# A change to a kernel

A Trainium2 kernel in Tile for eight cores. Each change is traced through the code before it is run; then its result is given, and at the end why.

## The inputs

From the reference program:

~~~python
kernel_name = 'mk_seq_postln_d1_jaxref_r4_d14bf5'
~~~

The reference program's inputs, by name, type and shape, before any split over the cores:

~~~text
L0_attn_x: bfloat16 [2, 4096, 256]
L0_attn_Wq: bfloat16 [256, 256]
L0_attn_bq: bfloat16 [256]
L0_attn_Wk: bfloat16 [256, 256]
L0_attn_bk: bfloat16 [256]
L0_attn_Wv: bfloat16 [256, 256]
L0_attn_bv: bfloat16 [256]
L0_attn_Wo: bfloat16 [256, 256]
L0_attn_bo: bfloat16 [256]
L0_ffn_W_r: bfloat16 [256, 256]
L0_ffn_W_k: bfloat16 [256, 256]
L0_ffn_W_v: bfloat16 [256, 256]
L0_ffn_mu_r: bfloat16 [256]
L0_ffn_mu_k: bfloat16 [256]
~~~

## The kernel

This version passes the check below. Parts that the changes do not touch are left out, as marked.

~~~python
import contextlib
import concourse.bass as bass
from concourse import mybir
from concourse.masks import make_identity
F32 = mybir.dt.float32
BF16 = mybir.dt.bfloat16
F16 = mybir.dt.float16
I32 = mybir.dt.int32
U16 = mybir.dt.uint16
ALU = mybir.AluOpType
ACTF = mybir.ActivationFunctionType
AX = mybir.AxisListType
PSUM = bass.MemoryType.PSUM
D, L, DH = 256, 4096, 16
NH = 4
TOK = 1024
NB = 8
# ... lines 18 to 23 stand in the diff
NR = [256, 244, 224, 211, 199, 188, 177, 164, 154, 146, 138, 125, 119, 112, 110, 98,
      93, 83, 76, 69, 62, 55, 47, 44, 38, 33, 28, 24, 20, 15, 14, 10]
PIECES = [(j * 48, min(48, RNK - j * 48)) for j in range(6)]
def input_shard_spec():
    hs = ("core_b", "hbm")
    return {"L0_attn_x": ("core_a", None, None),
            "L0_attn_Wq": (None, hs), "L0_attn_Wk": (None, hs), "L0_attn_Wv": (None, hs),
            "L0_attn_bq": (hs,), "L0_attn_bv": (hs,)}
def kernel(tc, ins, outs):
    nc = tc.nc
    out = outs[0]
    x = ins["L0_attn_x"]
# ... lines 36 to 39 left out
    with es:
        cst = es.enter_context(tc.sbuf_pool(name="cst", bufs=1))
        dram = es.enter_context(tc.tile_pool(name="dram", bufs=1, space=bass.MemoryType.DRAM))
        pre = es.enter_context(tc.sbuf_pool(name="pre", bufs=1))
        main_es = contextlib.ExitStack()
        big = main_es.enter_context(tc.sbuf_pool(name="big", bufs=1))
        wk = main_es.enter_context(tc.sbuf_pool(name="wk", bufs=2))
        idf = cst.tile([128, 128], F32, name="idf")
        make_identity(nc, idf[:])
        idb = cst.tile([128, 128], BF16, name="idb")
        nc.vector.tensor_copy(idb[:], idf[:])
        x_sb = [big.tile([128, KB // 2, D], BF16, name=f"x_sb{t}", tag=f"xs{t}") for t in range(2)]
        xv = x[0].rearrange("(n p) c -> p n c", p=128)
        for i in range(8):
            eng = nc.sync if i % 2 == 0 else nc.scalar
# ... lines 55 to 58 left out
            t = cst.tile([128, 2, 64], BF16, name="w_" + name)
# ... lines 60 to 64 left out
        with nc.allow_non_contiguous_dma(reason="small"):
            for h in range(NH):
                nc.sync.dma_start(out=bqb[32 * h:32 * h + 16, :],
                                    in_=ins["L0_attn_bq"][16 * h:16 * h + 16].rearrange("(p o) -> p o", o=1))
        bvb = cst.tile([128, 64], BF16, name="bvb")
        nc.sync.dma_start(out=bvb[:], in_=ins["L0_attn_bv"][:].partition_broadcast(128))
# ... lines 71 to 73 left out
        onesb = cst.tile([128, 128], BF16, name="onesb")
        nc.vector.memset(onesb[:], 1.0)
# ... lines 76 to 80 left out
        nc.vector.tensor_reduce(out=bl8[:], in_=idf[:].rearrange("p (l d) -> p l d", l=8), axis=AX.X, op=ALU.add)
        bl8b = cst.tile([128, 8], BF16, name="bl8b")
        nc.vector.tensor_copy(bl8b[:], bl8[:])
        kmask = cst.tile([128, 1], F32, name="kmask")
        nc.vector.tensor_reduce(out=kmask[:], in_=bl8[:].rearrange("p (h t) -> p t h", t=2)[:, 1, :], axis=AX.X, op=ALU.add)
        ramp = cst.tile([128, 8, 16], F32, name="ramp")
        nc.gpsimd.iota(ramp[:], [[0, 8], [256, 16]], base=0, channel_multiplier=0, allow_small_or_imprecise_dtypes=True)
        segoff = cst.tile([128, 1], F32, name="segoff")
# ... lines 89 to 114 stand in the diff
        nc.sync.dma_start(out=xl[:], in_=x[0][bass.ds(rloc * TOK, TOK), :].rearrange("(p n) c -> p n c", p=128))
        def load_w(name):
            t = pre.tile([128, 2, D], BF16, name="w_" + name)
            nc.sync.dma_start(out=t[:], in_=ins[name][:].rearrange("(k p) c -> p k c", p=128))
            return t
# ... lines 120 to 122 left out
        nc.sync.dma_start(out=bob[:], in_=ins["L0_attn_bo"][:].partition_broadcast(128))
        mu = pre.tile([128, 2, 2], BF16, name="mu")
        with nc.allow_non_contiguous_dma(reason="small"):
            nc.sync.dma_start(out=mu[:, 0, :], in_=ins["L0_ffn_mu_r"][:].rearrange("(k p) -> p k", p=128))
            nc.sync.dma_start(out=mu[:, 1, :], in_=ins["L0_ffn_mu_k"][:].rearrange("(k p) -> p k", p=128))
        muf = pre.tile([128, 2, 2], F32, name="muf")
        xb = pre.tile([128, NB, D], F32, name="xb")
        KA = [big.tile([128, L], F16, name=f"KA{t}") for t in range(2)]
        for t in range(2):
            nc.vector.memset(KA[t][:].bitcast(I32), 0x3C003C00)
        V = big.tile([128, KB, NH, 32], BF16, name="V")
        nc.vector.memset(V[:].rearrange("p a b c -> p (a b c)").bitcast(F32), 0.0)
        nc.vector.memset(V[:, :, :, 16:17], 1.0)
        psA_es = contextlib.ExitStack()
        psA = psA_es.enter_context(tc.tile_pool(name="psA", bufs=3, space=PSUM))
        psA1 = psA_es.enter_context(tc.tile_pool(name="psA1", bufs=1, space=PSUM))
        xs = cst.tile([128, 2, 4], F32, name="xs")
        for i in range(4):
            for k in range(2):
# ... lines 142 to 147 left out
                else:
                    nc.vector.tensor_scalar(out=xT[:, k, i * 8:(i + 1) * 8, :], in0=ps[:], scalar1=1.0, scalar2=None,
                                            op0=ALU.mult, op1=ALU.add, accum_out=xs[:, k, i:i + 1])
        xbar = cst.tile([128, 2], F32, name="xbar")
        nc.vector.tensor_reduce(out=xbar[:], in_=xs[:], axis=AX.X, op=ALU.add)
        xbm = cst.tile([128, 2], F32, name="xbm")
        nc.vector.tensor_scalar(out=xbm[:], in0=xbar[:], scalar1=1.0 / L, scalar2=None, op0=ALU.mult)
# ... lines 155 to 158 left out
        for k in range(2):
            nc.tensor.matmul(psk[:], WQKf[:, k, :], xbh[:, k, :], start=(k == 0), stop=(k == 1))
        kbar = cst.tile([128, 1], F32, name="kbar")
        nc.vector.tensor_reduce(out=kbar[:], in_=psk[:], axis=AX.X, op=ALU.add, negate=True)
        brow = cst.tile([128, 1], F32, name="brow")
        nc.vector.scalar_tensor_tensor(out=brow[:], in0=kbar[:], scalar=kmask[:], in1=bqb[:], op0=ALU.mult, op1=ALU.add)
        xTf = xT[:].rearrange("p k n c -> p k (n c)")
        nc.vector.memset(G[:, L:L + 8], 0.0)
        G2 = big.tile([128, L], BF16, name="G2")
        nsum = cst.tile([8, 4], F32, name="nsum")
        gh = big.tile([128, L], F16, name="gh")
        gl = big.tile([128, L], F16, name="gl")
        for i in range(4):
            ps = psA.tile([128, 2, 512], F32, name="psg", tag="s")
            for j in range(2):
                o = (i * 2 + j) * 512
                for k in range(2):
                    nc.tensor.matmul(ps[:, j, :], WQKf[:, k, :], xTf[:, k, o:o + 512], start=(k == 0), stop=(k == 1))
            src = ps[:].rearrange("p a b -> p (a b)")
            sl = slice(i * 1024, (i + 1) * 1024)
            nc.scalar.activation(out=G2[:, sl], in_=src, func=ACTF.Square, bias=brow[:])
            nc.vector.tensor_scalar(out=G[:, sl], in0=src, scalar1=brow[:], scalar2=None, op0=ALU.add)
            pn = psA.tile([8, 2, 512], F32, name="psn", tag="s")
            for j in range(2):
                nc.tensor.matmul(pn[:, j, :], bl8b[:], G2[:, i * 1024 + j * 512:i * 1024 + (j + 1) * 512], start=True, stop=True)
            nrm = wk.tile([8, 1024], F32, name="nrm")
            nc.scalar.activation(out=nrm[:], in_=pn[:].rearrange("p a b -> p (a b)"), func=ACTF.Copy, accum_out=nsum[:, i:i + 1])
            nc.sync.dma_start(out=N_dram[:, sl], in_=nrm[:])
        cur = big.tile([128, RNK], F32, name="cur")
        nc.sync.dma_start(out=cur[:], in_=N_dram[:].rearrange("l (s c) -> (l s) c", s=SEG))
        vt = big.tile([128, KB, 64], F32, name="vt", tag="vt")
        for i in range(4):
# ... lines 191 to 194 left out
            nc.scalar.copy(vt[:, i * 8:(i + 1) * 8, :], ps[:])
# ... lines 196 to 199 left out
        nc.tensor.transpose(pk[:], mk[:], idf[:])
# ... lines 201 to 214 left out
        srt = big.tile([128, RNK], F32, name="srt")
        i8 = big.tile([128, RNK], U16, name="i8")
        gidx = big.tile([128, RNK + 16], U16, name="gidx")
        nc.vector.memset(gidx[:, RNK:], 0)
        S16 = big.tile([128, L], F16, name="S16", tag="xs0")
        K16 = big.tile([128, L], F16, name="K16", tag="xs1")
        gp = main_es.enter_context(tc.sbuf_pool(name="gp", bufs=2))
        nxt = 0
        for r in range(RNK // 8):
# ... lines 224 to 226 left out
            if r + 1 < RNK // 8:
                new = wk.tile([128, RNK], F32, name="srtw")
                nc.vector.match_replace(new[:], srt[:, c8], cur[:], -1.0)
                cur = new
            r0, rn = PIECES[nxt]
            if 8 * r + 8 == r0 + rn:
                nxt += 1
                nc.vector.tensor_scalar(out=gidx[:, r0:r0 + rn], in0=i8[:, r0:r0 + rn], scalar1=segoff[:], scalar2=None,
                                        op0=ALU.add)
                n = rn * SEG
                nn = n if n % 6 == 0 else n + 1
                w = (nn + 15) // 16
                Gp = gp.tile([128, 768], F32, name="Gp")
                nc.gpsimd.indirect_copy(Gp[:, 0:nn], G[:, 0:L + 8], gidx[:, r0:r0 + w], True)
                cs = slice(r0 * SEG, (r0 + rn) * SEG)
                nc.gpsimd.tensor_copy(S16[:, cs], Gp[:, 0:n])
                for h in range(NH):
                    nc.sync.dma_start(out=K16[32 * h:32 * h + 16, cs], in_=S16[32 * h + 16:32 * h + 32, cs])
        for i in range(4):
            sl = slice(i * 1024, (i + 1) * 1024)
            nc.gpsimd.tensor_copy(gh[:, sl], G[:, sl])
            nc.gpsimd.tensor_tensor(out=gl[:, sl], in0=G[:, sl], in1=gh[:, sl], op=ALU.subtract)
        for h in range(NH):
            r = 64 * (h % 2)
            for j, s_ in enumerate((gh, gl, gh)):
                nc.sync.dma_start(out=KA[h // 2][r + 16 * j:r + 16 * j + 16, :], in_=s_[32 * h + 16:32 * h + 32, :])
        for i in range(4):
            nc.gpsimd.tensor_tensor(
                out=V[:, i * 8:(i + 1) * 8, :, 0:16],
                in0=vt[:, i * 8:(i + 1) * 8, :].rearrange("p n (h d) -> p n h d", h=NH),
                in1=bvb[:].rearrange("p (h d) -> p h d", h=NH).unsqueeze(1).to_broadcast([128, 8, NH, 16]), op=ALU.add)
        nc.gpsimd.tensor_tensor(out=xb[:], in0=xl[:], in1=bob[:].unsqueeze(1).to_broadcast([128, NB, D]), op=ALU.add)
        code = cst.tile([128, RNK], F32, name="code")
        nc.vector.tensor_scalar(out=code[:], in0=gidx[:, 0:RNK], scalar1=2048.0, scalar2=None, op0=ALU.is_ge)
        cod2 = cst.tile([128, RNK], F16, name="cod2")
        nc.vector.scalar_tensor_tensor(out=cod2[:], in0=gidx[:, 0:RNK], scalar=-2048.0, in1=code[:], op0=ALU.add, op1=ALU.add)
        psA_es.close()
        NCD = 4
        MN = big.tile([128, 32, NCD, NH], F32, name="MN")
        nc.vector.memset(MN[:], 1e30)
        SA = big.tile([128, 32, NH, 3], F32, name="SA")
        nc.vector.memset(SA[:], 0.0)
        with tc.tile_pool(name="psD", bufs=2, space=PSUM) as psD, tc.tile_pool(name="psE", bufs=2, space=PSUM) as psE, \
                tc.sbuf_pool(name="jk", bufs=2) as jk:
# ... lines 271 to 311 left out
            while di < len(dts) or ai < len(ats):
                go_d = di < len(dts) and (ai == len(ats) or td <= ta or (ats[ai][0], ats[ai][2] // 2) not in done)
                if go_d:
                    tk = dts[di]
# ... lines 316 to 319 left out
                else:
                    tk = ats[ai]
# ... lines 322 to 325 left out
        psB = psB_es.enter_context(tc.tile_pool(name="psB", bufs=2, space=PSUM))
# ... lines 327 to 340 left out
        pxn = psB.tile([32, 2, 128], F32, name="pxn", tag="b")
        for v in range(2):
            nc.tensor.transpose(pxn[:, v, :], XN[:, v, :], idf[:])
        rx = cst.tile([32, 2, 8], F32, name="rx")
        nc.vector.tensor_reduce(out=rx[:], in_=pxn[:].rearrange("p v (l s) -> p v l s", l=8), axis=AX.X, op=ALU.max)
        bnd = cst.tile([32, NH], F32, name="bnd")
        rxv = rx[:].rearrange("p v (h t) -> p v t h", t=2)
        nc.vector.tensor_tensor(out=bnd[:], in0=rxv[:, 0, 0], in1=rxv[:, 1, 1], op=ALU.mult)
        d2 = cst.tile([1, NH], F32, name="d2")
        nc.vector.tensor_tensor(out=d2[:], in0=rxv[0:1, 0, 0], in1=rxv[0:1, 0, 1], op=ALU.mult)
        nc.scalar.activation(out=d2[:], in_=d2[:], func=ACTF.Ln, bias=tiny[0:1, :])
        nc.scalar.activation(out=d2[:], in_=d2[:], func=ACTF.Exp, scale=0.5)
        pd2 = psB.tile([128, NH], F32, name="pd2", tag="b")
        nc.tensor.matmul(pd2[:], onesf[0:1, :], d2[:], start=True, stop=True)
        dlt = cst.tile([128, NH], F32, name="dlt")
        nc.vector.tensor_scalar(out=dlt[:], in0=pd2[:], scalar1=0.0011, scalar2=1e-3, op0=ALU.mult, op1=ALU.add)
        mneg = cst.tile([128, NH, 32], F32, name="mneg")
        nc.vector.tensor_reduce(out=mneg[:], in_=MN[:].rearrange("p i c h -> p h i c"), axis=AX.X, op=ALU.min)
        ss = cst.tile([128, NH, 32], F32, name="ss")
        nc.vector.tensor_reduce(out=ss[:], in_=SA[:].rearrange("p i h a -> p h i a"), axis=AX.X, op=ALU.add)
        ssc = cst.tile([128, NH, 32], F32, name="ssc")
        nc.vector.tensor_scalar(out=ssc[:], in0=ss[:], scalar1=1e-18, scalar2=1e18, op0=ALU.max, op1=ALU.min)
        lse = cst.tile([128, NH, 32], F32, name="lse")
        nc.scalar.activation(out=lse[:], in_=ssc[:], func=ACTF.Ln)
        ub = cst.tile([128, NH, 32], F32, name="ub")
        nc.vector.tensor_tensor(out=ub[:], in0=lse[:], in1=MN[:, :, 0, :].rearrange("p i h -> p h i"), op=ALU.subtract)
        ovf = cst.tile([128, NH, 32], F32, name="ovf")
# ... lines 368 to 374 stand in the diff
            nc.tensor.transpose(pt[:], mx[:], idf[:])
            m4 = wk.tile([NH, 1], F32, name="m4")
            nc.vector.tensor_reduce(out=m4[:], in_=pt[:], axis=AX.X, op=ALU.max)
            d4 = wk.tile([NH, NH], F32, name="d4")
            nc.vector.tensor_scalar(out=d4[:], in0=idf[0:NH, 0:NH], scalar1=m4[:], scalar2=None, op0=ALU.mult)
            ph = psB.tile([128, NH], F32, name="ph", tag="b")
# ... lines 381 to 409 stand in the diff
            pa = psB.tile([128, 2, NH, 32], F32, name="pa", tag="b")
            nc.tensor.matmul(pa[:, 0].rearrange("p h i -> p (h i)"), tri[:], Mf, start=True, stop=True)
            nc.tensor.matmul(pa[:, 1].rearrange("p h i -> p (h i)"), onesb[:], Mf, start=True, stop=True)
            tot = wk.tile([128, NH, 32], F32, name="tot")
            nc.vector.tensor_copy(tot[:], pa[:, 1])
            cum = wk.tile([128, NH, 32], F32, name="cum")
            for h in range(NH):
                nc.vector.tensor_tensor_scan(out=cum[:, h, :], data0=onesf[:, 0:32], data1=tot[:, h, :], initial=0.0,
                                             op0=ALU.mult, op1=ALU.add)
            nsel = cst.tile([128, NH], F32, name="nsel")
            nc.vector.tensor_copy(nsel[:], cum[:, :, 31])
            pos = wk.tile([128, NH, 32], F32, name="pos")
            nc.vector.tensor_tensor(out=pos[:], in0=cum[:], in1=tot[:], op=ALU.subtract)
            nc.vector.tensor_tensor(out=pos[:], in0=pa[:, 0], in1=pos[:], op=ALU.add)
            off = wk.tile([128, NH, 32], F32, name="off")
            nc.vector.tensor_scalar(out=off[:], in0=M[:], scalar1=-8192.0, scalar2=8192.0, op0=ALU.mult, op1=ALU.add)
            posi = wk.tile([128, NH * 32], I32, name="posi")
            nc.vector.tensor_tensor(out=posi[:], in0=pos[:].rearrange("p h i -> p (h i)"),
                                    in1=off[:].rearrange("p h i -> p (h i)"), op=ALU.add)
            lo4 = wk.tile([128, NH * 32], I32, name="lo4")
            nc.vector.tensor_scalar(out=lo4[:], in0=posi[:], scalar1=15, scalar2=None, op0=ALU.bitwise_and)
            hi4 = wk.tile([128, NH * 32], I32, name="hi4")
            nc.vector.tensor_scalar(out=hi4[:], in0=posi[:], scalar1=4, scalar2=None, op0=ALU.arith_shift_right)
            lof = wk.tile([128, NH * 32], F16, name="lof")
            nc.vector.tensor_copy(lof[:], lo4[:])
            hif = wk.tile([128, NH * 32], F16, name="hif")
            nc.vector.tensor_copy(hif[:], hi4[:])
            return thr, nsel, lof, hif
        CC = CAP // 16
# ... lines 439 to 445 stand in the diff
                                    in1=io16[:, 0:16].unsqueeze(1).to_broadcast([128, NH * 32, 16]), op=ALU.is_equal)
            nc.vector.tensor_tensor(out=Aoh[:], in0=Aoh[:],
                                    in1=tid[:].rearrange("p h i -> p (h i)").unsqueeze(2).to_broadcast([128, NH * 32, 16]),
                                    op=ALU.mult)
            pl = psB.tile([128, CC], F32, name="pl", tag="b")
            for i in range(32):
                for h in range(NH):
                    nc.tensor.matmul(pl[32 * h:32 * h + 16, :], Aoh[:, h * 32 + i, :], Boh[:, h * 32 + i, :],
                                     start=(i == 0), stop=(i == 31))
            v = wk.tile([128, CC], F32, name="v")
            nc.vector.memset(v[:], 0.0)
            for h in range(NH):
                nc.vector.tensor_copy(v[32 * h:32 * h + 16, :], pl[32 * h:32 * h + 16, :])
            e1 = wk.tile([128, CC], F32, name="e1")
            nc.vector.tensor_scalar(out=e1[:], in0=v[:], scalar1=0.0, scalar2=None, op0=ALU.is_lt)
            e2 = wk.tile([128, CC], F32, name="e2")
            nc.vector.tensor_scalar(out=e2[:], in0=v[:], scalar1=0.0, scalar2=float(L - 2047), op0=ALU.is_equal, op1=ALU.mult)
            tk = wk.tile([128, CC], F32, name="tk")
            nc.vector.scalar_tensor_tensor(out=tk[:], in0=v[:], scalar=2047.0, in1=e1[:], op0=ALU.add, op1=ALU.add)
            nc.vector.tensor_tensor(out=tk[:], in0=tk[:], in1=e2[:], op=ALU.add)
# ... lines 466 to 473 stand in the diff
            with nc.allow_non_contiguous_dma(reason="small"):
# ... lines 475 to 481 stand in the diff
        nc.vector.tensor_scalar(out=FL[:, 4:8], in0=thr[:], scalar1=0.0, scalar2=None, op0=ALU.is_le)
        nc.vector.tensor_scalar(out=FL[:, 8:12], in0=nsel[:], scalar1=CAP + 0.5, scalar2=None, op0=ALU.is_ge)
        thd = cst.tile([128, NH], F32, name="thd")
        nc.vector.tensor_tensor(out=thd[:], in0=thr[:], in1=dlt[:], op=ALU.add)
        gix, LT = make_list(psB, lof, hif, tid)
        psB_es.close()
        def attend(gix, LT, exact):
            at = contextlib.ExitStack()
            with at:
# ... lines 491 to 497 stand in the diff
                qh = sm.tile([128, CAP], F16, name="qh")
# ... lines 499 to 514 stand in the diff
                    nc.tensor.matmul(pc8[:], Wc[:], sq[:], start=True, stop=True)
                    cr = sm.tile([8, CAP], F32, name="cr")
# ... lines 517 to 526 stand in the diff
                    csl = sm.tile([128, NH, 3], F32, name="csl")
                    nc.vector.tensor_copy(csl[:], pct[:].rearrange("p b (h t) -> p t h b", t=2)[:, 0])
                def maxima(t):
                    K, Q = KA[t], QG[t]
                    mc = sm.tile([128, 2, 3, 8], F32, name="mc")
                    for b in range(3):
                        for c in range(8):
# ... lines 534 to 541 stand in the diff
                    nc.vector.tensor_reduce(out=m[:, 2 * t:2 * t + 2, :], in_=mc[:], axis=AX.X, op=ALU.max)
                    if not exact:
                        return
                    mh = sm.tile([128, 2, 3], F16, name="mh")
                    nc.vector.tensor_scalar(out=mh[:], in0=m[:, 2 * t:2 * t + 2, :], scalar1=-1.0, scalar2=None, op0=ALU.mult)
                    mm = sm.tile([128, 2, 2, 3], F32, name="mm")
                    nc.vector.tensor_copy(mm[:, :, 0, :], mh[:])
                    nc.vector.scalar_tensor_tensor(out=mm[:, :, 1, :], in0=m[:, 2 * t:2 * t + 2, :], scalar=-1.0, in1=mh[:],
                                                   op0=ALU.mult, op1=ALU.subtract)
                    pt = pm.tile([12, 128], F32, name="ptm", tag="m")
                    nc.tensor.transpose(pt[:], mm[:].rearrange("p e v b -> p (e v b)"), idf[:])
                    sh = sm.tile([12, 128], F16, name="sh")
                    nc.vector.tensor_copy(sh[:], pt[:])
# ... lines 555 to 569 stand in the diff
                                nc.tensor.matmul(ps[:, e, 0:CAP], K[r:r + 64, k * 128:(k + 1) * 128], Q[r:r + 64, :],
# ... lines 571 to 583 stand in the diff
                    nc.scalar.copy(pvs[:], pv[:])
                    for e in range(2):
                        h = 2 * t + e
                        pr = pm.tile([128, 3, 128], F32, name="pr", tag="m")
                        for b in range(3):
                            nc.tensor.matmul(pr[:, b, :], m[:, h, b:b + 1].to_broadcast([128, 128]), idf[:], start=True, stop=True)
                        rk = sm.tile([128, 3], F32, name="rk")
                        for b in range(3):
                            cmp = sm.tile([128, CAP], BF16, name="cmp")
                            nc.vector.tensor_scalar(out=cmp[:], in0=pr[:].rearrange("p a b -> p (a b)"), scalar1=m[:, h, b:b + 1],
                                                    scalar2=None, op0=ALU.is_gt, op1=ALU.add, accum_out=rk[:, b:b + 1])
                        sel = sm.tile([128, 3], F32, name="sel")
                        nc.vector.tensor_scalar(out=sel[:], in0=rk[:], scalar1=U - 0.5, scalar2=None, op0=ALU.is_lt)
                        pt = pm.tile([128, 3, 32], F32, name="pto", tag="m")
                        for b in range(3):
                            nc.tensor.transpose(pt[:, b, :], pvs[32 * e:32 * e + 32, b * 128:(b + 1) * 128],
                                                idf[32 * e:32 * e + 32, 32 * e:32 * e + 32])
                        rec = sm.tile([128, 3], F32, name="rec")
                        nc.vector.reciprocal(rec[:], pt[:, :, 16])
                        nc.vector.tensor_tensor(out=rec[:], in0=rec[:], in1=sel[:], op=ALU.mult)
                        o = sm.tile([128, 3, 16], BF16, name="o")
# ... lines 605 to 612 stand in the diff
                        for _ in other:
                            pass
                    pv = softmax_pv(t, other)
                    for _ in other:
                        pass
                    finish(t, pv)
                if not exact:
                    ok = sm.tile([128, NH, 3], F32, name="ok")
                    nc.vector.tensor_tensor(out=ok[:], in0=m[:], in1=thd[:].unsqueeze(2).to_broadcast([128, NH, 3]), op=ALU.is_ge)
                    okc = sm.tile([128, NH], F32, name="okc")
                    nc.vector.tensor_reduce(out=okc[:], in_=ok[:], axis=AX.X, op=ALU.add)
                    pok = pm.tile([128, NH], F32, name="pok", tag="m")
                    nc.tensor.matmul(pok[:], onesf[:], okc[:], start=True, stop=True)
                    nc.vector.tensor_scalar(out=FL[:, 12:16], in0=pok[:], scalar1=U - 0.5, scalar2=None, op0=ALU.is_lt)
                    dm = sm.tile([128, NH, 3], F32, name="dm")
                    nc.vector.tensor_tensor(out=dm[:], in0=m[:], in1=csl[:], op=ALU.subtract)
                    nc.vector.tensor_tensor(out=dm[:], in0=dm[:], in1=dm[:], op=ALU.mult)
                    nc.vector.tensor_scalar(out=FL[:, 16:28], in0=dm[:].rearrange("p h b -> p (h b)"), scalar1=160.0 ** 2,
                                            scalar2=None, op0=ALU.is_ge)
                    fs = sm.tile([128, 1], F32, name="fs")
                    nc.vector.tensor_reduce(out=fs[:], in_=FL[:], axis=AX.X, op=ALU.add)
                    pfl = pm.tile([1, 1], F32, name="pfl", tag="m")
# ... lines 635 to 644 stand in the diff
                for j, s_ in enumerate((gh, gh, gl)):
                    nc.sync.dma_start(out=QF[h // 2][r + 16 * j:r + 16 * j + 16, :], in_=s_[32 * h:32 * h + 16, :])
            mcs = big.tile([128, NH, 32, 4], F32, name="mcs")
            with tc.tile_pool(name="psF", bufs=3, space=PSUM) as psF:
                for i in range(32):
                    for h in range(NH):
                        r = 64 * (h % 2)
                        for c in range(4):
                            ps = psF.tile([128, 2, 512], F32, name="psf")
                            for j in range(2):
                                o = c * 1024 + j * 512
                                nc.tensor.matmul(ps[:, j, :], QF[h // 2][r:r + 48, i * 128:(i + 1) * 128],
                                                 KA[h // 2][r:r + 48, o:o + 512], start=True, stop=True)
                            nc.vector.tensor_reduce(out=mcs[:, h, i, c:c + 1], in_=ps[:].rearrange("p a b -> p (a b)"),
                                                    axis=AX.X, op=ALU.max)
            ubx = wk.tile([128, NH, 32], F32, name="ubx")
            nc.vector.tensor_reduce(out=ubx[:], in_=mcs[:], axis=AX.X, op=ALU.max)
            tkn = wk.tile([128, NH, 32], F32, name="tkn")
            nc.gpsimd.iota(tkn[:], [[0, NH], [128, 32]], base=0, channel_multiplier=1, allow_small_or_imprecise_dtypes=True)
            tge = wk.tile([128, NH, 32], F32, name="tge")
            nc.vector.tensor_scalar(out=tge[:], in0=tkn[:], scalar1=2048.0, scalar2=None, op0=ALU.is_ge)
# ... lines 666 to 672 stand in the diff
        late = es.enter_context(tc.sbuf_pool(name="late", bufs=1))
        wk2 = es.enter_context(tc.sbuf_pool(name="wk2", bufs=2))
        psS = es.enter_context(tc.tile_pool(name="psS", bufs=4, space=PSUM))
        psT = es.enter_context(tc.tile_pool(name="psT", bufs=4, space=PSUM))
        def wtrans(w, nm):
            t = late.tile([128, 2, D], BF16, name=nm)
            for k in range(2):
                ps = psS.tile([128, 2, 128], BF16, name="psw", tag="s")
                for m in range(2):
                    nc.tensor.transpose(ps[:, m, :], w[:, m, k * 128:(k + 1) * 128], idb[:])
                nc.scalar.copy(t[:, k, :], ps[:].rearrange("p a b -> p (a b)"))
            return t
# ... lines 685 to 693 stand in the diff
            cc.remote_dma_broadcast_einops(rcv[:], snd[:], remote_sem=rs, rearrange="R P S F -> S P R F")
# ... lines 695 to 702 stand in the diff
            n = len(srcs)
            mv = wk2.tile([128, n, 2], F32, name="mv")
            for j, s_ in enumerate(srcs):
                stt = wk2.tile([128, 6], F32, name="stt")
                nc.vector.bn_stats(stt[:], s_)
# ... lines 708 to 711 left out
            for j, s_ in enumerate(srcs):
                nc.vector.tensor_scalar(out=dsts[j], in0=s_, scalar1=mv[:, j, 0:1], scalar2=rs_[:, j:j + 1],
                                        op0=ALU.subtract, op1=ALU.mult)
        y1 = late.tile([128, NB, D], F32, name="y1")
        y1b = late.tile([128, NB, D], BF16, name="y1b")
        yT = late.tile([128, 2, NB + 1, 128], BF16, name="yT")
        oT = [wk2.tile([128, 2, 2, 128], BF16, name=f"oT{g}") for g in range(4)]
        hsum = [wk2.tile([128, 2, D], F32, name=f"hsum{g}") for g in range(4)]
        for g in range(4):
            ps = psS.tile([128, 2, 2, 128], BF16, name="pso", tag="s")
            for j in range(2):
                for k in range(2):
                    nc.tensor.transpose(ps[:, j, k, :], Ob[:, 2 * g + j, 2 * k:2 * k + 2, :].rearrange("p r d -> p (r d)"), idb[:])
            nc.scalar.copy(oT[g][:], ps[:])
# ... lines 726 to 783 left out
        for half in (1, 0):
# ... lines 785 to 802 left out
            for i in range(2):
                eng = nc.sync if i % 2 == 0 else nc.scalar
                eng.dma_start(out=ov[:, 4 * i:4 * i + 4, n0 * D:(n0 + 4) * D], in_=evo[:, 4 * i:4 * i + 4, :])
~~~

## The check

Each version is built for the chip and then run in the instruction-level simulator with its race detector on. The run must end, and the outputs must be finite and agree with the reference within bounds. A version can fail by a data race, a semaphore race, a deadlock, NaN or inf, wrong values, a read of memory that it has not written, or a refusal by the build. The simulator fills memory that was never written with NaN and refuses most reads of bytes that still belong to an earlier tile. Tile gives a tile its slot at its first write; tiles of one tag take their slots in the order in which the code first writes them, while other ready work may be reordered; a deadlock over slots is found when the kernel is built.

## Change 1, to the kernel above

~~~diff
--- before.py
+++ after.py
@@ -18,6 +18,7 @@
 KB = 32
 U = 307
 CAP = 384
+WARM = 18
 CSTAR = 340
 SEG, RNK = 16, 256
 EPS = 1e-5
@@ -89,26 +90,40 @@
         rm = cst.tile([128, 128], F32, name="rm")
         nc.vector.tensor_tensor(out=rm[:], in0=idf[:], in1=ramp[:].rearrange("p a b -> p (a b)"), op=ALU.mult)
         nc.vector.tensor_reduce(out=segoff[:], in_=rm[:], axis=AX.X, op=ALU.add)
-        hramp = cst.tile([128, NH, 32], F32, name="hramp")
-        nc.gpsimd.iota(hramp[:], [[1, NH], [0, 32]], base=0, channel_multiplier=0, allow_small_or_imprecise_dtypes=True)
-        hcol = cst.tile([128, 1], F32, name="hcol")
-        rm2 = cst.tile([128, 128], F32, name="rm2")
-        nc.vector.tensor_tensor(out=rm2[:], in0=idf[:], in1=hramp[:].rearrange("p a b -> p (a b)"), op=ALU.mult)
-        nc.vector.tensor_reduce(out=hcol[:], in_=rm2[:], axis=AX.X, op=ALU.add)
+        selH = cst.tile([128, 2, 128], F16, name="selH")
+        selL = cst.tile([128, 2, 128], F16, name="selL")
+        selS = cst.tile([8, 2, 128], F16, name="selS")
+        for t_ in (selH, selL, selS):
+            nc.gpsimd.memset(t_[:], 0.0)
+        for h in range(NH):
+            c = 64 * (h % 2)
+            one = idf[:, 32 * h:32 * h + 16]
+            for j in range(2):
+                nc.vector.tensor_copy(selH[:, h // 2, c + 16 * j:c + 16 * j + 16], one)
+            nc.vector.tensor_copy(selL[:, h // 2, c + 32:c + 48], one)
+            nc.vector.tensor_scalar(out=selS[:, h // 2, c + 48:c + 49], in0=idf[0:8, 2 * h:2 * h + 1], scalar1=-1.0,
+                                    scalar2=None, op0=ALU.mult)
         tri = cst.tile([128, 128], BF16, name="tri")
         tcol = cst.tile([128, 128], F32, name="tcol")
         nc.gpsimd.iota(tcol[:], [[1, 128]], base=0, channel_multiplier=-1, allow_small_or_imprecise_dtypes=True)
         nc.vector.tensor_scalar(out=tri[:], in0=tcol[:], scalar1=0.5, scalar2=None, op0=ALU.is_ge)
         io16 = cst.tile([128, 32], F16, name="io16")
         nc.gpsimd.iota(io16[:], [[1, 32]], base=0, channel_multiplier=0, allow_small_or_imprecise_dtypes=True)
+        sev = cst.tile([128, 8, 7], F32, name="sev")
+        nc.gpsimd.iota(sev[:], [[0, 8], [1, 7]], base=1, channel_multiplier=0, allow_small_or_imprecise_dtypes=True)
+        for it in range(8):
+            nc.vector.tensor_scalar(out=sev[:, it, :], in0=sev[:, it, :], scalar1=0.125 ** (it + 1), scalar2=None, op0=ALU.mult)
         Z = cst.tile([128, NH, 240], F16, name="Z")
         nc.gpsimd.memset(Z[:], 0.0)
         for h in range(NH):
             nc.vector.tensor_copy(Z[:, h, 112:128], idf[:, 32 * h:32 * h + 16])
-        zer = cst.tile([128, 1024], F32, name="zer")
+        zer = cst.tile([128, 256], F32, name="zer")
         nc.gpsimd.memset(zer[:], 0.0)
-        A_dram = dram.tile([L * NH, 16], BF16, name="A_dram")
-        nc.sync.dma_start(out=A_dram[:].rearrange("(p r) d -> p (r d)", p=128), in_=zer[:].bitcast(BF16))
+        A_dram = [dram.tile([L, 16], BF16, name=f"A_dram{h}") for h in range(NH)]
+        def clear_output():
+            for h in range(NH):
+                nc.sync.dma_start(out=A_dram[h][:].rearrange("(p r) d -> p (r d)", p=128), in_=zer[:].bitcast(BF16))
+        clear_output()
         L_dram = dram.tile([128, CAP // 16], I32, name="L_dram")
         N_dram = dram.tile([8, L], F32, name="N_dram")
         xl = pre.tile([128, NB, D], BF16, name="xl")
@@ -368,7 +383,7 @@
         nc.vector.tensor_scalar(out=ovf[:], in0=ss[:], scalar1=1e18, scalar2=1e6, op0=ALU.is_ge, op1=ALU.mult)
         nc.vector.tensor_tensor(out=ub[:], in0=ub[:], in1=ovf[:], op=ALU.add)
         nc.vector.scalar_tensor_tensor(out=ub[:], in0=mneg[:], scalar=-1.0, in1=ub[:], op0=ALU.mult, op1=ALU.max)
-        def select(psB, ub, iters, cstar):
+        def select(psB, ub, rounds, cstar):
             mx = wk.tile([128, NH], F32, name="mx")
             nc.vector.tensor_reduce(out=mx[:], in_=ub[:], axis=AX.X, op=ALU.max)
             pt = psB.tile([NH, 128], F32, name="ptmx", tag="b")
@@ -381,29 +396,36 @@
             nc.tensor.matmul(ph[:], onesf[0:NH, :], d4[:], start=True, stop=True)
             hi = wk.tile([128, NH], F32, name="hi")
             nc.vector.tensor_copy(hi[:], ph[:])
-            mid = wk.tile([128, NH], F32, name="mid")
-            nc.vector.tensor_scalar(out=mid[:], in0=hi[:], scalar1=0.5, scalar2=None, op0=ALU.mult)
-            w = 0.5
-            hw = wk.tile([128, iters, NH], F32, name="hw")
-            for it in range(iters):
-                nc.vector.tensor_scalar(out=hw[:, it, :], in0=hi[:], scalar1=0.5 ** (it + 1), scalar2=None, op0=ALU.mult)
-            for it in range(iters):
-                w *= 0.5
-                base = wk.tile([128, NH], F32, name="base")
-                nc.vector.scalar_tensor_tensor(out=base[:], in0=hw[:, it, :], scalar=-0.5, in1=mid[:], op0=ALU.mult, op1=ALU.add)
-                cm = wk.tile([128, NH, 32], BF16, name="cm")
-                nc.vector.tensor_tensor(out=cm[:], in0=ub[:], in1=mid[:].unsqueeze(2).to_broadcast([128, NH, 32]), op=ALU.is_ge)
-                cnt = wk.tile([128, NH], BF16, name="cnt")
+            hw = wk.tile([128, rounds, NH, 7], F32, name="hw")
+            for it in range(rounds):
+                nc.vector.tensor_tensor(out=hw[:, it], in0=hi[:].unsqueeze(2).to_broadcast([128, NH, 7]),
+                                        in1=sev[:, it, :].unsqueeze(1).to_broadcast([128, NH, 7]), op=ALU.mult)
+            base = None
+            for it in range(rounds):
+                if base is None:
+                    th = hw[:, 0]
+                else:
+                    tht = wk.tile([128, NH, 7], F32, name="tht")
+                    nc.vector.tensor_tensor(out=tht[:], in0=hw[:, it], in1=base[:].unsqueeze(2).to_broadcast([128, NH, 7]),
+                                            op=ALU.add)
+                    th = tht[:]
+                cm = wk.tile([128, NH, 7, 32], BF16, name="cm")
+                nc.vector.tensor_tensor(out=cm[:], in0=ub[:].unsqueeze(2).to_broadcast([128, NH, 7, 32]),
+                                        in1=th.unsqueeze(3).to_broadcast([128, NH, 7, 32]), op=ALU.is_ge)
+                cnt = wk.tile([128, NH * 7], BF16, name="cnt")
                 with nc.allow_low_precision(reason="counts up to 32"):
-                    nc.vector.tensor_reduce(out=cnt[:], in_=cm[:], axis=AX.X, op=ALU.add)
-                pc = psB.tile([128, NH], F32, name="pc", tag="b")
-                nc.tensor.matmul(pc[:], onesb[:], cnt[:], start=True, stop=True)
-                m2 = wk.tile([128, NH], F32, name="mid")
-                nc.vector.scalar_tensor_tensor(out=m2[:], in0=pc[:], scalar=cstar - 0.5, in1=hw[:, it, :], op0=ALU.is_ge, op1=ALU.mult)
-                nc.vector.tensor_tensor(out=m2[:], in0=m2[:], in1=base[:], op=ALU.add)
-                mid = m2
+                    nc.vector.tensor_reduce(out=cnt[:], in_=cm[:].rearrange("p h j i -> p (h j) i"), axis=AX.X, op=ALU.add)
+                pc = psB.tile([128, NH, 7], F32, name="pc", tag="b")
+                nc.tensor.matmul(pc[:].rearrange("p h j -> p (h j)"), onesb[:], cnt[:], start=True, stop=True)
+                got = wk.tile([128, NH, 7], F32, name="got")
+                nc.vector.scalar_tensor_tensor(out=got[:], in0=pc[:], scalar=cstar - 0.5, in1=th, op0=ALU.is_ge, op1=ALU.mult)
+                nb_ = wk.tile([128, NH], F32, name="base")
+                nc.vector.tensor_reduce(out=nb_[:], in_=got[:], axis=AX.X, op=ALU.max)
+                if base is not None:
+                    nc.vector.tensor_tensor(out=nb_[:], in0=nb_[:], in1=base[:], op=ALU.max)
+                base = nb_
             thr = cst.tile([128, NH], F32, name="thr")
-            nc.vector.scalar_tensor_tensor(out=thr[:], in0=hi[:], scalar=-w, in1=mid[:], op0=ALU.mult, op1=ALU.add)
+            nc.vector.tensor_copy(thr[:], base[:])
             M = wk.tile([128, NH, 32], BF16, name="M")
             nc.vector.tensor_tensor(out=M[:], in0=ub[:], in1=thr[:].unsqueeze(2).to_broadcast([128, NH, 32]), op=ALU.is_ge)
             Mf = M[:].rearrange("p h i -> p (h i)")
@@ -439,7 +461,7 @@
         def make_list(psB, lof, hif, tid):
             Bt = big.tile([128, 4096], F16, name="Boh", tag="vt")
             Boh = Bt[:, 0:NH * 32 * CC].rearrange("p (a c) -> p a c", c=CC)
-            nc.vector.tensor_tensor(out=Boh, in0=hif[:].unsqueeze(2).to_broadcast([128, NH * 32, CC]),
+            nc.gpsimd.tensor_tensor(out=Boh, in0=hif[:].unsqueeze(2).to_broadcast([128, NH * 32, CC]),
                                     in1=io16[:, 0:CC].unsqueeze(1).to_broadcast([128, NH * 32, CC]), op=ALU.is_equal)
             Aoh = big.tile([128, NH * 32, 16], F16, name="Aoh", tag="aoh")
             nc.vector.tensor_tensor(out=Aoh[:], in0=lof[:].unsqueeze(2).to_broadcast([128, NH * 32, 16]),
@@ -466,8 +488,7 @@
             gix = wk.tile([128, CC], U16, name="gix")
             nc.vector.tensor_copy(gix[:], tk[:])
             li = wk.tile([128, CC], I32, name="li")
-            nc.vector.tensor_scalar(out=li[:].rearrange("p (c b) -> p b c", c=8),
-                                    in0=tk[:].rearrange("p (b c) -> p b c", c=8), scalar1=4.0, scalar2=hcol[:], op0=ALU.mult, op1=ALU.add)
+            nc.vector.tensor_copy(li[:].rearrange("p (c b) -> p b c", c=8), tk[:].rearrange("p (b c) -> p b c", c=8))
             nc.sync.dma_start(out=L_dram[:], in_=li[:])
             LT = cst.tile([128, NH, 3], I32, name="LT")
             lv = L_dram[:].rearrange("(h s) (c b) -> c s h b", h=NH, c=8)
@@ -475,7 +496,7 @@
                 for c in range(8):
                     nc.sync.dma_start(out=LT[16 * c:16 * c + 16, :, :], in_=lv[c, 0:16])
             return gix, LT
-        thr, nsel, lof, hif = select(psB, ub, 9, CSTAR)
+        thr, nsel, lof, hif = select(psB, ub, 3, CSTAR)
         t2 = cst.tile([128, NH], F32, name="t2")
         nc.vector.scalar_tensor_tensor(out=t2[:], in0=thr[:], scalar=0.99, in1=thr[:], op0=ALU.mult, op1=ALU.mult)
         nc.vector.tensor_tensor(out=FL[0:32, 0:4], in0=bnd[:], in1=t2[0:32, :], op=ALU.is_ge)
@@ -491,7 +512,7 @@
                 pm = at.enter_context(tc.tile_pool(name="pm", bufs=3, space=PSUM))
                 pe = at.enter_context(tc.tile_pool(name="pe", bufs=2, space=PSUM))
                 pv_ = at.enter_context(tc.tile_pool(name="pv", bufs=1, space=PSUM))
-                pp = at.enter_context(tc.sbuf_pool(name="pp", bufs=3))
+                pp = at.enter_context(tc.sbuf_pool(name="pp", bufs=4))
                 sm = at.enter_context(tc.sbuf_pool(name="sm", bufs=2))
                 Qg = sm.tile([128, CAP], F32, name="Qg")
                 nc.gpsimd.indirect_copy(Qg[:], G[:], gix[:], True)
@@ -499,16 +520,23 @@
                 nc.vector.tensor_copy(qh[:], Qg[:])
                 ql = sm.tile([128, CAP], F16, name="ql")
                 nc.vector.tensor_tensor(out=ql[:], in0=Qg[:], in1=qh[:], op=ALU.subtract)
-                QG = [sm.tile([128, CAP], F16, name=f"QG{t}") for t in range(2)]
+                QG = [sm.tile([128, CAP], F16, name=f"QG{t}", bufs=1) for t in range(2)]
+                QS = [sm.tile([128, CAP], F16, name=f"QS{t}", bufs=1) for t in range(2)]
+                pq = [pm.tile([128, CAP], F32, name="pq", tag="m") for t in range(2)]
                 for t in range(2):
-                    nc.vector.memset(QG[t][:], 0.0)
-                for h in range(NH):
-                    for j, s_ in enumerate((qh, qh, ql)):
-                        eng = nc.sync if (h + j) % 2 == 0 else nc.scalar
-                        eng.dma_start(out=QG[h // 2][64 * (h % 2) + 16 * j:64 * (h % 2) + 16 * j + 16, :],
-                                      in_=s_[32 * h:32 * h + 16, :])
+                    nc.tensor.matmul(pq[t][:], selH[:, t, :], qh[:], start=True, stop=False)
+                    nc.tensor.matmul(pq[t][:], selL[:, t, :], ql[:], start=False, stop=True)
+                    if t == 0:
+                        nc.vector.tensor_copy(QG[t][:], pq[t][:])
+                    else:
+                        nc.scalar.copy(QG[t][:], pq[t][:])
+                    if exact:
+                        nc.scalar.copy(QS[t][:], pq[t][:])
                 m = sm.tile([128, NH, 3], F32, name="m")
                 if not exact:
+                    for w_ in range(WARM):
+                        pw_ = pm.tile([128, 512], F32, name="pw_", tag="m")
+                        nc.tensor.matmul(pw_[:], onesb[:], xTf[:, 0, w_ * 128:w_ * 128 + 512], start=True, stop=True)
                     sq = sm.tile([128, CAP], BF16, name="sq")
                     nc.scalar.activation(out=sq[:], in_=Qg[:], func=ACTF.Square)
                     pc8 = pm.tile([8, CAP], F32, name="pc8", tag="m")
@@ -517,10 +545,11 @@
                     nc.scalar.activation(out=cr[:], in_=pc8[:], func=ACTF.Ln, bias=tiny[0:8, :])
                     nc.scalar.activation(out=cr[:], in_=cr[:], func=ACTF.Exp, scale=0.5)
                     sh8 = sm.tile([8, CAP], F16, name="sh8")
-                    nc.vector.tensor_scalar(out=sh8[:], in0=cr[:], scalar1=-1.0, scalar2=None, op0=ALU.mult)
-                    for h in range(NH):
-                        eng = nc.sync if h % 2 == 0 else nc.scalar
-                        eng.dma_start(out=QG[h // 2][64 * (h % 2) + 48:64 * (h % 2) + 49, :], in_=sh8[2 * h:2 * h + 1, :])
+                    nc.vector.tensor_copy(sh8[:], cr[:])
+                    for t in range(2):
+                        psh = pm.tile([128, CAP], F32, name="psh", tag="m")
+                        nc.tensor.matmul(psh[:], selS[:, t, :], sh8[:], start=True, stop=True)
+                        nc.vector.tensor_tensor(out=QS[t][:], in0=psh[:], in1=QG[t][:], op=ALU.add)
                     pct = pm.tile([128, 3, 8], F32, name="pct", tag="m")
                     for b in range(3):
                         nc.tensor.transpose(pct[:, b, :], cr[:, b * 128:(b + 1) * 128], idf[0:8, 0:8])
@@ -534,8 +563,8 @@
                             pss = [pm.tile([128, 512], F32, name="psm", tag="m") for e in range(2)]
                             for e in range(2):
                                 r = 64 * e
-                                nc.tensor.matmul(pss[e][:], Q[r:r + 48, b * 128:(b + 1) * 128],
-                                                 K[r:r + 48, c * 512:(c + 1) * 512], start=True, stop=True)
+                                nc.tensor.matmul(pss[e][:], Q[r:r + 64, b * 128:(b + 1) * 128],
+                                                 K[r:r + 64, c * 512:(c + 1) * 512], start=True, stop=True)
                             for e in range(2):
                                 nc.vector.tensor_reduce(out=mc[:, e, b, c:c + 1], in_=pss[e][:], axis=AX.X, op=ALU.max)
                             yield
@@ -555,15 +584,15 @@
                     for e in range(2):
                         for v in range(2):
                             eng = nc.sync if v == 0 else nc.gpsimd
-                            eng.dma_start(out=Q[64 * e + 48 + v:64 * e + 49 + v, :], in_=sh[6 * e + 3 * v:6 * e + 3 * v + 3, :])
+                            eng.dma_start(out=QS[t][64 * e + 48 + v:64 * e + 49 + v, :], in_=sh[6 * e + 3 * v:6 * e + 3 * v + 3, :])
                     yield
                 def softmax_pv(t, other):
-                    K, Q = KA[t], QG[t]
+                    K, Q = KA[t], QS[t]
                     pv = pv_.tile([64, CAP], F32, name="pvt")
-                    prev = None
-                    for k in range(KB + 1):
-                        P = None
-                        if k < KB:
+                    prev = []
+                    for k2 in range(0, KB + 2, 2):
+                        new = []
+                        for k in range(k2, min(k2 + 2, KB)):
                             ps = pe.tile([128, 2, 512], F32, name="pss")
                             for e in range(2):
                                 r = 64 * e
@@ -571,13 +600,14 @@
                                                  start=True, stop=True)
                             P = pp.tile([128, 2, CAP], BF16, name="P")
                             nc.scalar.activation(out=P[:], in_=ps[:, :, 0:CAP], func=ACTF.Exp, scale=0.25)
-                        if k % 4 != 3:
-                            next(other, None)
-                        if prev is not None:
+                            new.append((k, P))
+                            if k % 4 != 3:
+                                next(other, None)
+                        for k, P in prev:
                             for e in range(2):
-                                nc.tensor.matmul(pv[32 * e:32 * e + 32, :], V[:, k - 1, 2 * t + e, :], prev[:, e, :],
-                                                 start=(k == 1), stop=(k == KB))
-                        prev = P
+                                nc.tensor.matmul(pv[32 * e:32 * e + 32, :], V[:, k, 2 * t + e, :], P[:, e, :],
+                                                 start=(k == 0), stop=(k == KB - 1))
+                        prev = new
                     return pv
                 def finish(t, pv):
                     pvs = sm.tile([64, CAP], F32, name="pvs")
@@ -605,8 +635,13 @@
                         nc.vector.tensor_tensor(out=o[:], in0=pt[:, :, 0:16], in1=rec[:].unsqueeze(2).to_broadcast([128, 3, 16]),
                                                 op=ALU.mult)
                         for b in range(3):
-                            nc.gpsimd.indirect_dma_start(A_dram[:], bass.IndirectOffsetOnAxis(ap=LT[:, h, b:b + 1], axis=0),
-                                                         o[:, b, :], None, bounds_check=L * NH - 1, oob_is_err=False)
+                            sc = nc.gpsimd.indirect_dma_start(
+                                A_dram[h][:], bass.IndirectOffsetOnAxis(ap=LT[:, h, b:b + 1], axis=0),
+                                o[:, b, :], None, bounds_check=L - 1, oob_is_err=False)
+                            if not exact:
+                                for other_ in scat[h]:
+                                    tc.declare_no_dep(sc.ins, other_.ins.name, reason="rows of different tokens")
+                                scat[h].append(sc)
                 for t in range(2):
                     other = maxima(t)
                     if exact:
@@ -635,10 +670,11 @@
                     nc.tensor.matmul(pfl[:], fs[:], onesf[:, 0:1], start=True, stop=True)
                     nc.vector.tensor_copy(flag[:], pfl[:])
         flag = cst.tile([1, 1], I32, name="flag")
+        scat = [[] for h in range(NH)]
         attend(gix, LT, False)
         fv = nc.values_load(flag[0:1, 0:1], min_val=0, max_val=1 << 20)
         with tc.If(fv > 0):
-            nc.sync.dma_start(out=A_dram[:].rearrange("(p r) d -> p (r d)", p=128), in_=zer[:].bitcast(BF16))
+            clear_output()
             QF = [big.tile([128, L], F16, name=f"QF{t}", tag=f"xs{t}") for t in range(2)]
             for h in range(NH):
                 r = 64 * (h % 2)
@@ -666,7 +702,7 @@
             tidx = wk.tile([128, NH, 32], F16, name="tidx")
             nc.vector.scalar_tensor_tensor(out=tidx[:], in0=tkn[:], scalar=-2048.0, in1=tge[:], op0=ALU.add, op1=ALU.add)
             with tc.tile_pool(name="psB2", bufs=2, space=PSUM) as psB2:
-                _, _, lof, hif = select(psB2, ubx, 24, U)
+                _, _, lof, hif = select(psB2, ubx, 8, U)
                 gix, LT = make_list(psB2, lof, hif, tidx)
             attend(gix, LT, True)
         main_es.close()
@@ -685,9 +721,15 @@
         WrT, WkT, WvT = wtrans(Wr, "WrT"), wtrans(Wfk, "WkT"), wtrans(Wfv, "WvT")
         nc.vector.tensor_copy(muf[:], mu[:])
         snd = late.tile([128, 8, NB * 64], BF16, name="snd")
-        av = A_dram[:].rearrange("(r p n h) d -> p r (n h d)", r=4, p=128, n=NB)
-        nc.sync.dma_start(out=snd[:, 0:4, :], in_=av)
-        nc.scalar.dma_start(out=snd[:, 4:8, :], in_=av)
+        for h in range(NH):
+            av = A_dram[h][:].rearrange("(r p n) d -> p r (n d)", r=4, p=128)
+            for g in range(2):
+                eng = nc.sync if g == 0 else nc.scalar
+                ld = eng.dma_start(out=snd[:, 4 * g:4 * g + 4, h * 128:(h + 1) * 128], in_=av)
+                for sc in scat[h]:
+                    tc.add_manual_dep(ld.ins, sc.ins.name,
+                                      mybir.DependencyInfo(mybir.DependencyClass.Sync, mybir.DependencyReason.DATA),
+                                      reason="rows of every scatter")
         rcv = late.tile([128, 8, NB * 64], BF16, name="rcv")
         with tc.collective(replica_groups=groups, shared_outs=[rcv[:]], sems=1) as cc:
             (rs,) = cc.sems
@@ -695,8 +737,10 @@
             cc.wait_inc(rs, 16, acquire=[rcv[:]])
         Ob = late.tile([128, NB, 4, 64], BF16, name="Ob")
         p4 = nc.vector.partition_id()
-        nc.vector.tensor_copy(Ob[:].rearrange("p n r d -> p r n d"),
-                              rcv[:, bass.ds((p4 // 4) * 4, 4), :].rearrange("p r (n d) -> p r n d", n=NB))
+        for h in range(NH):
+            nc.vector.tensor_copy(
+                Ob[:, :, :, 16 * h:16 * h + 16].rearrange("p n r d -> p r n d"),
+                rcv[:, bass.ds((p4 // 4) * 4, 4), h * 128:(h + 1) * 128].rearrange("p r (n d) -> p r n d", n=NB))
         epsc = late.tile([128, 1], F32, name="epsc")
         nc.vector.memset(epsc[:], EPS)
         def layernorm(dsts, srcs):
~~~

### Trace

1. Hunks in order.
 - `WARM = 18`.
 - `cst`: `hramp`, `hcol`, `rm2` removed; `selH`, `selL`, `selS`, `sev` added; `zer` shrinks to [128, 256]; `A_dram` becomes four [L, 16] tiles with `clear_output`.
 - `select`: 7-threshold rounds replace bisection; `hw`, `tht`, `cm`, `cnt`, `pc`, `got`, `base`.
 - `make_list`: `Boh` built on GpSimd; `li` is the bare token. Calls use 3 and 8 rounds.
 - `attend`: `pp` has 4 slots; `QG`, `QS` built by matmul through `pq`, `psh`; 18 `pw_` matmuls; `maxima` contracts 64 rows; `softmax_pv` steps by pairs; scatters go per head with `declare_no_dep` and the list `scat`.
 - Tail: eight loads of `snd` with manual dependencies; four copies into `Ob`.

2. Constants. Are the selectors fully written? `nc.gpsimd.memset(t_[:], 0.0)` covers all three before the copies. For h=0, c=0: `selH` columns 0..31 pick partitions 0..15 twice, and `selL` columns 32..47 pick them once. For h=3, c=64, t=1: partitions 96..111 go to columns 64..95 and 96..111. `selS` for h=3 puts -1 at row 6, column 112. `sev` is 1..7 in each of 8 rows, scaled in place by 1/8 up to 8^-8; round index 7 is the last used. All are written before use.

3. Output buffers. `zer[:].bitcast(BF16)` is 512 per partition; `A_dram[h]` as "(p r) d" gives 32·16 = 512. The count agrees.

4. `select`, by hand. Round 0 has th = j·hi/8. `got` keeps th where the count is at least cstar, and max gives the largest kept or 0. Round 1 adds j·hi/64 to the base; where none qualifies, `got` is 0 and `op=ALU.max` with `base` restores it. After three rounds the threshold is the largest qualifying multiple of hi/512. Old code: nine steps, ending `mid - w*hi` with w = 2^-10, also a multiple of hi/512. Eight rounds match 24 bits. The selected set is therefore unchanged apart from rounding.
 Shapes: `ub` broadcasts to [128, 4, 7, 32], with three free dims, as `V`'s add already has. `pc` is [128, 28] F32, one bank, and `cnt` ≤ 32 is exact in BF16. Only one PSUM input occurs per VectorE instruction. `base` has two slots: round it reads the old one and writes the other; the slot written in the next round belongs to a base whose readers were all written earlier. No cycle.

5. `make_list`. Could GpSimd meet PSUM? `hif`, `io16` and `Boh` are SBUF tiles, and a compare is elementwise work; the Trainium skill's GPSIMD page bars PSUM but names no ban on compares, and does not list accepted ALU operations. That leaves a small residual risk. `Boh` takes the `vt` slot, whose readers are GpSimd adds into `V`, written earlier.
 `li`: padding gives tk = 0 + 2047 + (4096 - 2047) = 4096; `bounds_check=L - 1` is 4095, so padding is dropped. Token 0: -2048 + 2047 + 1 = 0. Token 2048: 1 + 2047 = 2048. Indices suit the per-head buffers.

6. Space. `cm` adds 2·1536 bytes, `hw` 2·512, `tht` and `got` 2·112 each, `pp` 1536. `sm` holds four single-slot `QG`/`QS` tiles of 768 bytes, equal to two double-slot `QG` before. `cst` drops 3072 from `zer` and 1024 from `hramp`/`rm2`, and adds 1536 plus 224. Net growth is near 4 KiB; the total cannot be formed from the printed lines. PSUM: `pm` 3 banks, `pe` 2·2, `pv` 1, eight in all.

7. `QG` by matmul. Rows 0..15 and 16..31 of each 64 hold qh, 32..47 hold ql, 48..63 zero. Every output column is addressed by `selH[:, t, :]` with `start=True`, so all 128 rows are written; the second matmul accumulates in the same region. The two `pq` tiles are separate banks, so neither first matmul clears the other's bits. Does a NaN reach the sum through unused rows of `qh`? `Qg` gathers from `G`, computed for all 128 partitions, with padding index 4096 zeroed by `nc.vector.memset(G[:, L:L + 8], 0.0)`. The unused bias rows of `bqb` lie in omitted lines, but the old norm matmul with `bl8b` already contracted all 128 rows of `G2`, so a NaN there would have failed the working version too.
 64-row contraction in `maxima`: `KA` rows 48..63 were memset to 0x3C00, finite, and `QG` is zero there. Sum unchanged.

8. `QS`. Non-exact: `psh` has -cr at row 48 (112) and zero elsewhere; adding `QG` gives the old operand. `sh8` is now positive and `selS` carries the sign. Exact: `QS` is a copy of `pq`, then rows 48 and 49 receive `sh`; rows 50..63 are zero. `QS` is written fully on both branches before `softmax_pv`.

9. Warm matmuls. Last slice is 17·128 = 2176 to 2688, inside 4096. `pw_` is 2 KiB, one bank, never read, so its slot frees after its own matmul. `pq`'s readers precede them in the code. Is `xT` still live? Its declaration stands in omitted lines; no printed tile shows its tag. `Aoh` has `tag="aoh"` whose partner, if any, is unseen. A residual, not a finding.

10. `softmax_pv`. k2=0: P0, P1, no products. k2=2: P2, P3, then products of 0 and 1. k2=16: P16, P17, then 14 and 15. k2=32: `new` is empty, products of 30 and 31, `stop` at 31. Four `P` live against four slots; P4 needs P0's slot, whose readers were written at k2=2. `next(other)` now runs 24 times instead of 25; does the tail reduction of `maxima` go missing? After the call `for _ in other: pass` drains it before `finish`. The two heads write quadrants 0 and 1, so their groups stay apart in `has_written`.

11. Scatters. Three per head lose their mutual edges. Are the rows disjoint? `LT` holds each selected token at one position, and padding is dropped; no row repeats. Is every scatter after the initial clear? If the edge came only through the first scatter, issue on the GpSimd queue behind that wait would carry it to the others, but with the mutual edges removed nothing printed fixes that order; how the builder keeps writers is not printed. The `o` tile has two slots, and its release depends on all accessors. The final loads: `tc.add_manual_dep(ld.ins, sc.ins.name, ...Sync...)` names all three scatters for both `g`, so completion of each is awaited rather than issue order. The DMA page warns that same-queue DMAs are unordered; these explicit waits meet that.
 In the `If`, `clear_output()` has no manual edge to the first two scatters. If the builder kept only the last writer, that would race, but only when `fv > 0`; the selection is unchanged, so nothing in the diff makes that branch likelier.

12. Tail. "(r p n) d" gives n = 8, n·d = 128, filling `snd[..., h*128:(h+1)*128]`; four heads cover 512, both halves of dim 1. `Ob[..., 16*h:16*h+16]` from [128, 4, 8, 16] restores h-major order within 64. All bytes are written before use.

13. Weighing. No certain fault was found. The riskiest new access is the read of `A_dram[h]` after unordered scatters, closed by the `add_manual_dep` loop over `scat[h]`. Remaining risks, in order: a race reported between scatters or with the clear, the life of `xT`, space, and the GpSimd compare. The forecast is that the version passes.

Verdict before the run: it passes the check (chance of passing: 75 in 100).

### Result

The version was refused by the build.

~~~text
AssertionError: tensor_tensor on nc.gpsimd: is_equal with in0 dt.float16, in1 dt.float16 and out dt.float16 has no Pool-engine datapath: with a floating-point out the Pool engine runs only pow, or add, subtract and mult on floating-point inputs (neuron-cc: NCC_IBIR766 "the Pool engine only supports pow/add/subtract/mult for float TensorTensor", or NCC_IXCG966 / NCC_IXCG083 when in0 is a 32- or 64-bit integer); use nc.vector.tensor_tensor
~~~

## Trying a fix

Step 5 of the trace met this fault and left it as "a small residual risk". The refused instruction is the `Boh` compare in `make_list`, which change 1 moved to `nc.gpsimd.tensor_tensor`: `hif`, `io16` and `Boh` are all F16 and the op is `is_equal`, outside pow, add, subtract and mult.

~~~diff
--- before.py
+++ after.py
@@ -462,5 +462,5 @@
             Bt = big.tile([128, 4096], F16, name="Boh", tag="vt")
             Boh = Bt[:, 0:NH * 32 * CC].rearrange("p (a c) -> p a c", c=CC)
-            nc.gpsimd.tensor_tensor(out=Boh, in0=hif[:].unsqueeze(2).to_broadcast([128, NH * 32, CC]),
+            nc.vector.tensor_tensor(out=Boh, in0=hif[:].unsqueeze(2).to_broadcast([128, NH * 32, CC]),
                                     in1=io16[:, 0:CC].unsqueeze(1).to_broadcast([128, NH * 32, CC]), op=ALU.is_equal)
             Aoh = big.tile([128, NH * 32, 16], F16, name="Aoh", tag="aoh")
~~~

VectorE ran this compare in the version that passed, with the same operands, so the refusal should go. The other printed GpSimd `tensor_tensor` calls only add or subtract on floats. The patch adds no tile and no bytes. What the refusal may have hidden remains: the SBUF total, the scatters without mutual edges against both calls of `clear_output`, and the life of `xT` under the `pw_` matmuls. These weigh moderately. Chance of passing: 77 in 100.

The patched version was refused by the build.

~~~text
ValueError: Not enough space for pool "sm" with 20.875 kb per partition, max_allocated=0 in MemoryType.SB. There was 17.65625 kb per partition left
Pool allocated at kernel.py:516
~~~

### A second try, on top of the first

The first fault is gone: the compare builds, and a space fault that it hid now shows. Pool `sm` of `attend` needs 20.875 kb per partition and 17.65625 kb is left, 3296 bytes short. `QG` and `QS` with `bufs=1` take what double `QG` took. The printed growth lies elsewhere: `pp` gains 1536 bytes, and `wk` about 4.5 KiB, of which the wider `cm` adds 2·(1792 - 256) = 3072; `cst` gives back about 2.3 KiB. Step 6 foresaw near 4 KiB but could form no total. A repair has to free 3296 bytes. `nrm` holds two `wk` slots of 4096 bytes and is last read by the stores into `N_dram`, before `select`. Giving `cm` its tag frees 2·1792 = 3584 bytes and keeps the four `pp` slots of the paired loop.

~~~diff
--- before.py
+++ after.py
@@ -197,5 +197,5 @@
             for j in range(2):
                 nc.tensor.matmul(pn[:, j, :], bl8b[:], G2[:, i * 1024 + j * 512:i * 1024 + (j + 1) * 512], start=True, stop=True)
-            nrm = wk.tile([8, 1024], F32, name="nrm")
+            nrm = wk.tile([8, 1024], F32, name="nrm", tag="nrm")
             nc.scalar.activation(out=nrm[:], in_=pn[:].rearrange("p a b -> p (a b)"), func=ACTF.Copy, accum_out=nsum[:, i:i + 1])
             nc.sync.dma_start(out=N_dram[:, sl], in_=nrm[:])
@@ -410,5 +410,5 @@
                                             op=ALU.add)
                     th = tht[:]
-                cm = wk.tile([128, NH, 7, 32], BF16, name="cm")
+                cm = wk.tile([128, NH, 7, 32], BF16, name="cm", tag="nrm")
                 nc.vector.tensor_tensor(out=cm[:], in0=ub[:].unsqueeze(2).to_broadcast([128, NH, 7, 32]),
                                         in1=th.unsqueeze(3).to_broadcast([128, NH, 7, 32]), op=ALU.is_ge)
~~~

The saving of 3584 bytes exceeds the shortfall by 288, provided that `nrm` and `cm` share slots sized to the larger. All readers of `nrm` stand before `select`, so the shared slots bring only satisfied waits and no cycle; two slots for `cm` remain. The exact call of `attend` drops `sq`, `cr` and `sh8`, so its `sm` should be smaller. Still untested are the scatters against `clear_output`, and the life of `xT`. Chance of passing: 74 in 100.

The patched version passed the check.

The run confirms that the compare builds on VectorE and that the tag on `nrm` and `cm` leaves room for `sm`; the patched version was not run on a chip. The patch cures both faults. It gives up the `Boh` compare on GpSimd, and `cm` must now wait for the slots of `nrm`. Another saving lies in `hw`, 896 bytes a slot, which could share the 1024-byte slots of `srtw`; its 1792 bytes alone would fall short.

## Why change 1 failed

The deciding rule comes from the build's message: with a floating-point out, the Pool engine's `tensor_tensor` runs pow, or add, subtract and mult on floating-point inputs. Before the change the engine, `nc.vector`, protected the compare. The second rule is one of space: pools open together must fit one partition's budget at once, each tag taking its slots at the size of its largest tile. The two-slot `wk` stays open during `attend`, so its growth is lost to `sm`.

On a chip. The build refuses this version, so no program exists and nothing reaches a chip.

The trace in hindsight. Step 5 went wrong. It quoted no dtypes, checked that the operands lie in SBUF, and let the compare through as "elementwise work"; step 13 ranked that risk last. What was assumed is that an operation which the page does not ban is accepted. The forecast fell with that step.

The printed code gave a hint: the GpSimd `tensor_tensor` calls visible in the passing kernel use `ALU.add` and `ALU.subtract` only, while the printed compares stand on `nc.vector`. No earlier line vouched for a Pool compare.

Step 6 counted the growth rightly and said that the total could not be formed from the printed lines. The second run supplied it: the growth alone was a fault, hidden behind the first. With the margin unknown, a net growth of near 4 KiB deserved more weight than third place among the risks, and the `nrm` slots, idle by the time of `select`, were in print.

Step 10's count of four live `P` against four slots holds. The patched version kept the scatters, `clear_output` and the `pw_` matmuls as change 1 wrote them, and the check reported no race. That does not show whether the arm under `tc.If(fv > 0)` was taken, so step 11's worry about the clear inside it is not settled by the pass alone.

To carry over. When a change moves a `tensor_tensor` from `nc.vector` to `nc.gpsimd`, check the operation together with the dtypes of both inputs and the output: by the message, a floating-point out allows only pow, or add, subtract and mult on floating-point inputs, so a compare such as `is_equal` with a floating-point out is refused there and belongs on `nc.vector`, as the message advises. When a change also makes a long-lived pool grow and the spare space is unknown, look for a tag in that pool whose tiles are no longer read and let the new tile share its slots.
